# A change to a kernel

A Trainium2 kernel in raw Bass. Each change is traced through the code before it is run; then its result is given, and at the end why.

## The inputs

From the reference program:

~~~python
kernel_name = 'mk_vit_tower_d1_tok_img768_r4_37714f'
~~~

The reference program's inputs, by name, type and shape:

~~~text
x: float32 [64, 3, 112, 112]
L0_tok_ln1_g: float32 [3840]
L0_tok_ln1_b: float32 [3840]
L0_tok_w1: float32 [3840, 192]
L0_tok_b1: float32 [192]
L0_tok_ln2_g: float32 [960]
L0_tok_ln2_b: float32 [960]
L0_tok_w2: float32 [960, 192]
L0_tok_b2: float32 [192]
L0_attn_ln_g: float32 [192]
L0_attn_ln_b: float32 [192]
L0_attn_qw: float32 [192, 192]
L0_attn_qb: float32 [192]
L0_attn_kw: float32 [192, 192]
L0_attn_kb: float32 [192]
L0_attn_vw: float32 [192, 192]
L0_attn_vb: float32 [192]
L0_attn_inw: float32 [576, 192]
L0_attn_inb: float32 [576]
L0_attn_mow: float32 [192, 192]
L0_attn_mob: float32 [192]
L0_attn_ow: float32 [192, 192]
L0_attn_ob: float32 [192]
L0_ffn_norm1_w: float32 [192]
L0_ffn_norm1_b: float32 [192]
L0_ffn_qkv_w: float32 [576, 192]
L0_ffn_qkv_b: float32 [576]
L0_ffn_proj_w: float32 [192, 192]
L0_ffn_proj_b: float32 [192]
L0_ffn_norm2_w: float32 [192]
L0_ffn_norm2_b: float32 [192]
L0_ffn_w_gate: float32 [192, 8]
L0_ffn_W1: float32 [8, 192, 768]
L0_ffn_b1: float32 [8, 768]
L0_ffn_W2: float32 [8, 768, 192]
L0_ffn_b2: float32 [8, 192]
~~~

## The kernel

This version passes the check below. Parts that the changes do not touch are left out, as marked.

~~~python
from contextlib import ExitStack
import concourse.bass as bass
from concourse import mybir
F32 = mybir.dt.float32
BF16 = mybir.dt.bfloat16
I32 = mybir.dt.int32
U32 = mybir.dt.uint32
ALU = mybir.AluOpType
ACT = mybir.ActivationFunctionType
X = mybir.AxisListType.X
P = 128
B = 64
G = 7
T = G * G
D = 192
H2 = D // 2
# ... lines 17 to 20 left out
KC = CELL * CELL * CH // P
PATCH = 5 * CELL * CELL * CH
WAVE = PATCH // 4
NA = 7 * B
NB = 6 * B
# ... lines 26 to 29 left out
FRONT = 3
AH = 12
AHD = D // AH
NP = B // 2
E = 8
HID = 768
HC = HID // P
# ... lines 37 to 42 stand in the diff
UNIT_AT = [(1, 2, 16), (2, 1, 16), (3, 0, 32)]
C_ID = 0
C_MK = C_ID + P
# ... lines 46 to 49 left out
C_EPS = C_NH + 2
C_EI = C_EPS + 2
C_VAL = C_EI + E
C_ER = C_VAL + 2
# ... lines 54 to 60 stand in the diff
            if not full and not 0 <= t - lag < n:
                return None
            return (t - lag, (u - lag) % unroll, k + (u - lag) // unroll)
        return item
    first = -(-(depth - 1) // unroll)
    last = n // unroll
    for t in range(first * unroll):
        slot(at(t, t // unroll, t % unroll, False))
    with eng.Fori(first, last) as k:
        for u in range(unroll):
            slot(at(unroll * k + u, k, u, True))
    for t in range(last * unroll, n + depth - 1):
        slot(at(t, t // unroll, t % unroll, False))
class Windows:
    def __init__(self, nc, ctx, sb, sem, A, const, ones, xnT, wqkv, colg, mowT, owT, hall, base_d, h2_d, pe1, pt1, pp, s):
        self.nc, self.const, self.xnT, self.wqkv, self.colg, self.mowT, self.owT = nc, const, xnT, wqkv, colg, mowT, owT
        self.hall, self.base_d, self.h2_d, self.pe1, self.pt1, self.pp, self.s = hall, base_d, h2_d, pe1, pt1, pp, s
        own = ExitStack()
        self.stg = sb("stg", [H2 + 1, 2, 2, 3, P], to=own)
        self.qkv = sb("qkv", [P, 2, 3, 3 * D], to=own)
        self.prod = sb("prod", [P, 3, 3, D], to=own)
        self.sc = sb("sc", [P, 3, 3, WH], to=own)
        self.ex = sb("ex", [P, 3, 3, WH], to=own)
        self.mx = sb("mx", [P, 3, WH], to=own)
        self.ob = sb("ob", [P, 3, D], to=own)
        self.oT = sb("oT", [H2, 2, 3 * P], to=own)
        self.gall = sb("gall", [H2, 2, POS, B], to=own)
        self.g12 = sb("g12", [H2, 2, 15, B], to=own)
        self.accT = sb("accT", [H2, 2, 2 * TT, B], to=own)
        self.st3 = sb("st3", [H2 + 1, 2, 2, P], to=own)
        own.close()
        self.stg_set, self.stg_used, self.qkv_mm, self.qkv_out, self.qkv_free = sem("stg_set"), sem("stg_used"), sem("qkv_mm"), sem("qkv_out"), sem("qkv_free")
        self.w_sc, self.w_ex, self.w_o, self.o_T, self.o_out = sem("w_sc"), sem("w_ex"), sem("w_o"), sem("o_T"), sem("o_out")
        self.so_mm, self.so_out, self.pooled, self.gelu_set, self.acc_set = sem("so_mm"), sem("so_out"), sem("pooled"), sem("gelu_set"), sem("acc_set")
        self.st3_set, self.st3_used, self.mix_mm, self.h2_set = sem("st3_set"), sem("st3_used"), sem("mix_mm"), sem("h2_set")
    def gpsimd(self, pool):
# ... lines 97 to 99 left out
        def slot(item):
            if (it := item(0)):
                i, u, _ = it
                pool.wait_ge(self.stg_used, i + 1)
                for h in range(2):
                    src = xnT[:, h, bass.ds(FRONT + 6 * i, 6), :].rearrange("p (w s) b -> p s w b", s=3)
# ... lines 106 to 108 left out
        def mix(item):
            i, u, _ = item(0)
# ... lines 111 to 114 left out
    def tensor(self, pe):
        nc, mm = self.nc, self.nc.tensor.matmul
        pe1, pt1, pp, stg = self.pe1, self.pt1, self.pp, self.stg
        ident = self.const[:, C_ID:C_ID + P]
# ... lines 119 to 129 left out
        def slot(item):
            a, c = item(0), item(2)
            if c:
                i, u, _ = c
# ... lines 134 to 139 left out
            if a:
                i, u, _ = a
                pe.wait_ge(self.stg_set, i + 1)
                qkv(i, u, 0)
            if c:
                i, u, _ = c
# ... lines 146 to 151 left out
            if a:
                i, u, _ = a
# ... lines 154 to 157 left out
        def mix(item):
            i, u, _ = item(0)
# ... lines 160 to 165 left out
    def scalar(self, act):
        nc = self.nc
        pe1, pt1, pp, gall, colg = self.pe1, self.pt1, self.pp, self.gall, self.colg
# ... lines 169 to 174 left out
        def slot(item):
            a, b, c = item(0), item(1), item(2)
            if c:
                i, u, _ = c
# ... lines 179 to 182 left out
            if c:
                i, u, _ = c
                act.wait_ge(self.so_mm, i + 1)
                for m in range(2):
                    dst = gall[:, m, bass.ds(6 * i, 6), :].rearrange("p (w s) b -> p s w b", s=3)
# ... lines 188 to 192 left out
            if b:
                i, u, _ = b
# ... lines 195 to 202 left out
    def vector(self, dve):
        nc, v, xnT, qkv, prod = self.nc, self.nc.vector, self.xnT, self.qkv, self.prod
        dve.wait_ge(self.s["xh_out"], 25)
        for src, dst, n in ((FRONT, FRONT + 48, 15), (FRONT + 48, FRONT + 63, 3)):
# ... lines 207 to 219 left out
        def slot(item):
            if not (it := item(1)):
                return
            i, u, _ = it
# ... lines 224 to 228 left out
            sc, ex, mx = self.sc, self.ex, self.mx
# ... lines 230 to 266 left out
        def mix(item):
            i, u, _ = item(0)
            dve.wait_ge(self.mix_mm, i + 1)
            row = self.hall[:, bass.ds(i, 1), :].rearrange("p o d -> p (o d)")
            v.tensor_tensor(row, row, self.pp[:, u, 0:D], ALU.add).then_inc(self.h2_set, 1)
        run_slots(dve, TT, 1, mix)
    def sync(self, sp, bs_st, last):
        for n in range(4):
            sp.wait_ge(bs_st[n], 112)
        sp.dma_start(self.hall[:, 0:TT], self.base_d.rearrange("(i t) b d -> (t b) i d", t=2)).then_inc(self.s["base_ld"], 16)
        for g in range(5):
            sp.wait_ge(self.h2_set, 5 * g + 5)
            for q in range(2):
                dst = self.h2_d.rearrange("b (i t) d -> t b i d", t=2)[q, :, 5 * g:5 * g + 5, :]
# ... lines 281 to 296 stand in the diff
        self.st = sb("st", [P, 32], to=own)
        self.bn = sb("bn", [P, 2, 6], to=own)
        self.xh2 = sb("xh2", [P, D], to=own)
# ... lines 300 to 302 left out
        self.vbd = sb("vbd", [P, 2, 6, 2 * (AHD + 1)], to=own)
        self.pm = sb("pm", [P, AH, B], to=own)
        self.mx2 = sb("mx2", [P, AH], to=own)
# ... lines 306 to 313 stand in the diff
        self.i8 = sb("i8", [P, E], U32, to=own)
        self.idx = sb("idx", [P, 2], to=own)
# ... lines 316 to 363 stand in the diff
                g.tensor_tensor(st[:, 2:3], st[:, 1:2], eps, ALU.add)
                pool.drain()
                g.tensor_tensor(st[:, 2:3], st[:, 2:3], mhalf, ALU.pow)
# ... lines 367 to 373 left out
                g.tensor_tensor(st[:, 3:4], st[:, 3:4], mhalf, ALU.pow).then_inc(self.a_r, 1)
            if c:
                i = c[0]
                pool.wait_ge(self.c_var, i + 1)
                g.tensor_tensor(st[:, 8:9], st[:, 7:8], eps, ALU.add)
                pool.drain()
                g.tensor_tensor(st[:, 8:9], st[:, 8:9], mhalf, ALU.pow).then_inc(self.c_r, 1)
# ... lines 381 to 410 stand in the diff
        dve.wait_ge(self.s["h2_st"], 160)
        dve.drain()
        v.memset(self.pm[:], 0.0)
        v.memset(self.vbd[:], 0.0)
        dve.drain()
        v.memset(self.vbd[0:T, :, :, AHD:AHD + 1], 1.0)
        v.memset(self.vbd[B:B + T, :, :, 2 * AHD + 1:2 * AHD + 2], 1.0)
        v.memset(self.acc[:], 0.0)
# ... lines 419 to 429 stand in the diff
            return t[:, bass.ds(i, 1), :].rearrange("p o d -> p (o d)")
        def stats(src, k, bnk):
            v.bn_stats(self.bn[:, bnk], src)
# ... lines 433 to 451 stand in the diff
                    for h in range(2):
# ... lines 453 to 504 stand in the diff
                dve.drain()
                v.tensor_tensor(t[:, 1:3], self.oh[:], t[:, 0:1].to_broadcast([P, 2, E]), ALU.mult)
# ... lines 507 to 525 stand in the diff
        dve.drain()
        v.tensor_scalar(cnt256, cnt, 1 / ROWS, None, ALU.mult)
        dve.drain()
# ... lines 529 to 538 left out
        dve.drain()
        v.tensor_tensor(ge, js.unsqueeze(2).to_broadcast([P, NT, E]), cum.unsqueeze(1).to_broadcast([P, NT, E]), ALU.is_ge)
        dve.drain()
# ... lines 542 to 613 stand in the diff
                    last = f(self.xT2[0:H2, h], pt1[0:H2, 0, h * P:(h + 1) * P], ACT.Identity, bias=colg[:, h, 4:5], scale=colg[:, h, 3:4])
                last.then_inc(self.a_xT, 1)
            if n1 is not None:
                act.wait_ge(self.b_pv, n1)
                for m in range(2):
                    for e in range(2):
                        src = pp[m * B:m * B + T, 0, 256:256 + D].rearrange("p (h e d) -> p h e d", e=2, d=AHD)[:, :, e]
                        last = f(self.vbd[e * B:e * B + T, m, :, e * (AHD + 1):e * (AHD + 1) + AHD], src, ACT.Copy)
                last.then_inc(self.a_v, 1)
# ... lines 623 to 629 stand in the diff
            i, u, h = b
            act.wait_ge(self.e_T, i + 1)
            f(self.xsT[:].rearrange("p h n -> p (h n)"), pt1[0:H2, 0, :], ACT.Copy).then_inc(self.e_xT, 1)
        def hidden(item):
# ... lines 634 to 636 left out
            act.wait_ge(self.y_free, i + 1)
# ... lines 638 to 643 left out
            act.drain().then_inc(self.e_free, 1)
# ... lines 645 to 648 left out
    def tensor(self, pe):
        nc, mm, T_, pe1, pt1, pp = self.nc, self.nc.tensor.matmul, self.nc.tensor.transpose, self.pe1, self.pt1, self.pp
        ident, const = self.const[:, C_ID:C_ID + P], self.const
# ... lines 652 to 658 stand in the diff
                pe.wait_ge(self.b_on, n2)
                for m in range(2):
                    for h in range(2):
# ... lines 662 to 673 stand in the diff
                pe.wait_ge(self.a_k, n1)
                for g in range(2):
                    for m in range(2):
                        for h in range(2):
                            rows = H2 + h
                            mm(pp[0:H2, g, m * P:(m + 1) * P], self.wqk[0:rows, h, g * D + m * H2:g * D + (m + 1) * H2],
                               self.xT2[0:rows, h], start=(h == 0), stop=(h == 1))
# ... lines 681 to 686 stand in the diff
                    last = T_(pe1[:, n // 4, (n % 4) * P:(n % 4 + 1) * P], self.pm[:, 2 * n:2 * n + 2].rearrange("p h k -> p (h k)"), ident)
                last.then_inc(self.b_pT, 1)
            if n3 is not None:
                pe.wait_ge(self.c_out, n3 + 1)
                mm(pe1[:, 2, 256:256 + D], self.onT[0:H2, 0], self.wproj[0:H2, 0], start=True, stop=False)
                mm(pe1[:, 2, 256:256 + D], self.onT[:, 1], self.wproj[:, 1], start=False, stop=True).then_inc(self.c_proj, 1)
            if n5 is not None:
                pe.wait_ge(self.d_out, n5 + 1)
                for h in range(2):
                    last = mm(pe1[:, 3, 256:256 + E], self.xnT2[:, h], self.wgate[:, h], start=(h == 0), stop=(h == 1))
                last.then_inc(self.d_lg, 1)
            if n2 is not None:
                pe.wait_ge(self.b_pTo, n2 + 1)
                pe.wait_ge(self.a_v, n2 + 1)
# ... lines 701 to 705 left out
            if n0 is not None:
                pe.wait_ge(self.a_x, n0 + 1)
                pe.wait_ge(self.a_xT, n0)
# ... lines 709 to 717 stand in the diff
                pe.wait_ge(self.b_on, n2 + 1)
                pe.wait_ge(self.c_var, n2)
# ... lines 720 to 726 stand in the diff
        def expert(item):
            if (b := item(2)):
                i, u, h = b
                pe.wait_ge(self.e_xT, i + 1)
                for n in range(HC):
                    if n % 2 == 0:
                        pe.wait_ge(self.e_g, 3 * i + n // 2 + 1)
                    for m in range(2):
                        last = mm(pe1[:, n // 2, (n % 2) * ROWS:(n % 2 + 1) * ROWS], self.w1[:, u, m, n * P:(n + 1) * P], self.xsT[:, m], start=(m == 0), stop=(m == 1))
                    if n % 2:
                        last.then_inc(self.e_h, 1)
            if (a := item(1)):
                i, u, h = a
                pe.wait_ge(self.e_w[u], 48 * h + 48)
                pe.wait_ge(self.e_xT, i)
                for k in range(2):
                    for n in range(2):
                        last = T_(pt1[0:H2, 0, n * ROWS + k * P:n * ROWS + (k + 1) * P], self.xs[:, u, k, n * H2:(n + 1) * H2], ident)
                last.then_inc(self.e_T, 1)
            if (c := item(3)):
                i, u, h = c
                pe.wait_ge(self.e_g, 3 * i + 6)
                pe.wait_ge(self.e_w2[u], 32 * h + 32)
                pe.wait_ge(self.y_free, i + 1)
                for k in range(2):
                    for n in range(HC):
                        last = mm(pp[:, u, k * D:(k + 1) * D], self.hT[:, u, n, k * P:(k + 1) * P], self.w2[:, u, n], start=(n == 0), stop=(n == HC - 1))
                last.then_inc(self.e_y, 1)
        run_slots(pe, NT, 5, expert)
    def sync(self, sp):
        A, hall = self.A, self.hall
        sp.wait_ge(self.init, 2)
        for dst, src in ((self.wqk[0:H2], A["qkvT"]), (self.wqk[H2:H2 + 1, 1], A["qkvb"]), (self.wproj[0:H2], A["projT"]),
                         (self.wproj[H2:H2 + 1, 1], A["projb"]), (self.wgate[:], A["wgate"]), (self.n2[:, 0], A["n2"][0:1].to_broadcast([P, D])),
                         (self.n2[:, 1], A["n2"][1:2].to_broadcast([P, D]))):
            sp.dma_start(dst, src).then_inc(self.hw_ld, 16)
        for q in range(2):
            src = self.h2_d.rearrange("(i q) t d -> q t i d", q=2)[q, 0:T]
            for g in range(2):
                sp.dma_start(hall[q * B:q * B + T, 16 * g:16 * g + 16], src[:, 16 * g:16 * g + 16]).then_inc(self.h_ld, 16)
        sp.dma_start(self.xs_d[E * R:E * R + ROWS].rearrange("(k p) d -> p k d", k=2), self.zero[:]).then_inc(self.zero_st, 16)
        sp.wait_ge(self.meta_set, 1)
# ... lines 769 to 783 stand in the diff
            if b:
                i, u, h = b
                e = sp.value_load(self.meta[0:1, 0, bass.ds(i, 1)], min_val=0, max_val=E - 1)
# ... lines 787 to 802 stand in the diff
    with ctx:
        def sem(name):
            return ctx.enter_context(nc.semaphore(name))
        def ps(name, shape):
            return ctx.enter_context(nc.psum_tensor(name, shape, F32))
        def sb(name, shape, dt=F32, to=None):
            return (to or ctx).enter_context(nc.sbuf_tensor(name, shape, dt))
        def dram(name, shape, dt=F32):
# ... lines 811 to 818 stand in the diff
        xnT = sb("xnT", [H2, 2, FRONT + POS, B])
        wqkv = sb("wqkv", [H2 + 1, 2, 3 * D])
        colg = sb("colg", [H2, 2, 5])
# ... lines 822 to 854 left out
        pe1 = ps("pe1", [P, 4, 512])
        pt1 = ps("pt1", [P, 2, 512])
        pp = ps("pp", [P, 2, 512])
        c_ld, w_ld, w_ld2 = sem("c_ld"), sem("w_ld"), sem("w_ld2")
        ones_set = sem("ones_set")
        bias_mm, bias_out = sem("bias_mm"), sem("bias_out")
        wm_set, sum_mm, sum_out = sem("wm_set"), sem("sum_mm"), sem("sum_out")
        fold_mm, fold_out = sem("fold_mm"), sem("fold_out")
        x_ld = [sem("x_ld0"), sem("x_ld1"), sem("x_ld6")]
        raw_ld = sem("raw_ld")
        wave_set, wsq_set, sq_half, sq_free, sqs_set = sem("wave_set"), sem("wsq_set"), sem("sq_half"), sem("sq_free"), sem("sqs_set")
        tok_mm, tok_free = sem("tok_mm"), sem("tok_free")
        xh_set, xh_T, xh_out = sem("xh_set"), sem("xh_T"), sem("xh_out")
        bs_set = sem("bs_set")
        var_set, var_r = sem("var_set"), sem("var_r")
        hvar_set, hvar_r = sem("hvar_set"), sem("hvar_r")
        bs_st = [sem(f"bs_st{n}") for n in range(4)]
        NTOK = 25
# ... lines 873 to 879 stand in the diff
                return "last", 6, 14 * r + 6, 7
            i, j = (0, pos) if pos < 3 else (1, pos - 4)
# ... lines 882 to 888 left out
        def _(sp):
            sp.dma_start(const[:], A["consts"]).then_inc(c_ld, 16)
            for dst, src in ((gb[:], A["gb"]), (trow[:], A["tok_b"]), (w2[:], A["w2"])):
                sp.dma_start(dst, src).then_inc(w_ld, 16)
            for s in range(5):
                sp.dma_start(w1[:, s], A["w1"][:, s]).then_inc(w_ld, 16)
            for dst, src in ((inw[:], A["inw"]), (qkw[:], A["qkw"]), (inb[H2:H2 + 1, :], A["inb"]),
                             (colg[:], A["cols"]), (mowT[:], A["mowT"]), (owT[0:H2], A["owT"]), (owT[H2:H2 + 1, 1, :], A["ob"])):
                sp.dma_start(dst, src).then_inc(w_ld2, 16)
            def load_x(i, b):
                if b < 2:
                    sp.dma_start(xm[:, b].rearrange("p a c n -> p a (c n)"), A["xm"][bass.ds(i, 2)].rearrange("a p f -> p a f")).then_inc(x_ld[b], 16)
                else:
                    sp.dma_start(x6[:].rearrange("p a c n -> p (a c n)"), A["x6"][bass.ds(i, 1)].rearrange("a p f -> p (a f)")).then_inc(x_ld[2], 16)
# ... lines 903 to 937 left out
        def _(act):
            def squares(u, b, loads, a):
                act.wait_ge(x_ld[b], loads)
                act.wait_ge(sq_free, 2 * u + a + 1)
                src = xm[:, b, a].rearrange("p c n -> p (c n)") if b < 2 else x6[:, 2 * a:2 * a + 2].rearrange("p q c n -> p (q c n)")
# ... lines 943 to 946 left out
            def store(n, pos, r):
                _, _, t0, dt = tile_of(r, pos)
# ... lines 949 to 956 left out
            def put_T(n, pos, r):
                _, _, t0, dt = tile_of(r - 1, 6) if pos == 0 else tile_of(r, pos - 1)
                act.wait_ge(xh_T, n + 1)
                for h in range(2):
                    src = pt1[0:H2, pos % 2, h * P:(h + 1) * P].rearrange("p (t b) -> p t b", t=2)
                    for q in range(1 if dt == 1 else 2):
                        dst = xnT[:, h, bass.ds(FRONT + t0 + q * dt, 3 - dt if dt == 1 else 1), :]
# ... lines 964 to 990 left out
        def _(pool):
            nc.gpsimd.memset(ones[:], 1.0).then_inc(ones_set, 1)
            nc.gpsimd.memset(xh[:, 2], 0.0).then_inc(ones_set, 1)
            def add_squares(u, b, a):
                pool.wait_ge(sq_half, 2 * u + a + 1)
                if b < 2:
                    dst = sqs[:, b, a]
                    src = [sqt[:, c * NA:(c + 1) * NA] for c in range(KC)]
# ... lines 999 to 1234 left out
def lay_out(inputs):
# ... lines 1236 to 1330 left out
    c[:, C_VAL] = real
    c[:, C_VAL + 1] = np.where(real, 0, FAR)
    c[:, C_ER:C_ER + E] = np.arange(E) * R
# ... lines 1334 to 1339 stand in the diff
    import numpy as np
    import concourse.bacc as bacc
# ... lines 1342 to 1349 left out
~~~

## The check

Each version is built for the chip and then run in the instruction-level simulator with its race detector on. The run must end, and the outputs must be finite and agree with the reference within bounds. A version can fail by a data race, a semaphore race, a deadlock, NaN or inf, wrong values, a read of memory that it has not written, or a refusal by the build. The simulator fills memory that was never written with NaN and refuses most reads of bytes that still belong to an earlier tile.

## Change 1, to the kernel above

~~~diff
--- before.py
+++ after.py
@@ -37,6 +37,7 @@
 ROWS = 256
 NT = (2 * B * T + E * (ROWS - 1)) // ROWS
 R = B * T + ROWS
+DX = D + 1
 NROW = E * R + ROWS
 FAR = 1 << 20
 TT = (T + 1) // 2
@@ -54,7 +55,8 @@
 C_J = C_ER + E
 C_L8 = C_J + NT
 C_TRI = C_L8 + E * E
-NCONST = C_TRI + P
+C_ROW = C_TRI + P
+NCONST = C_ROW + 2 * NP
 def run_slots(eng, n, depth, slot, unroll=2):
     def at(t, k, u, full):
         def item(lag):
@@ -281,16 +283,16 @@
                 sp.dma_start(dst, self.hall[q * B:(q + 1) * B, 5 * g:5 * g + 5]).then_inc(self.s["h2_st"], 16)
         sp.wait_ge(self.s["h2_st"], 160)
 class Heads:
-    def __init__(self, nc, ctx, sb, sem, A, const, ones, colg, hall, h2_d, xs_d, ys_d, out, pe1, pt1, pp, s):
+    def __init__(self, nc, ctx, sb, sem, A, const, ones, colg, hall, h2_d, xs_d, yy_d, out, pe1, pt1, pp, s):
         self.nc, self.A, self.const, self.ones, self.colg, self.hall = nc, A, const, ones, colg, hall
-        self.h2_d, self.xs_d, self.ys_d, self.out = h2_d, xs_d, ys_d, out
+        self.h2_d, self.xs_d, self.yy_d, self.out = h2_d, xs_d, yy_d, out
         self.pe1, self.pt1, self.pp, self.s = pe1, pt1, pp, s
         self.wqk = sb("wqk", [H2 + 1, 2, 3 * D])
         self.wproj = sb("wproj", [H2 + 1, 2, D])
         self.wgate = sb("wgate", [H2, 2, E])
         self.n2 = sb("n2", [P, 2, D])
         self.gates = sb("gates", [P, NP, 2])
-        self.dest = sb("dest", [P, NP, 2], I32)
+        self.egs = sb("egs", [P, NP])
         self.meta = sb("meta", [1, 3, NT], I32)
         own = ExitStack()
         self.x2 = sb("x2", [P, NP, D], to=own)
@@ -306,8 +308,8 @@
         self.pT = sb("pT", [P, 6, P], to=own)
         self.on = sb("on", [P, D], to=own)
         self.onT = sb("onT", [H2 + 1, 2, P], to=own)
-        self.xn = sb("xn", [P, D], to=own)
-        self.xsrc = sb("xsrc", [P, D], to=own)
+        self.xn = sb("xn", [P, 2, D], to=own)
+        self.xsrc = sb("xsrc", [P, 2, 2, DX], to=own)
         self.xnT2 = sb("xnT2", [H2, 2, P], to=own)
         self.lg = sb("lg", [P, E], to=own)
         self.m8 = sb("m8", [P, E], to=own)
@@ -316,48 +318,47 @@
         self.oh = sb("oh", [P, 2, E], to=own)
         self.ohs = sb("ohs", [P, E], to=own)
         self.acc = sb("acc", [P, E], to=own)
-        self.eg = sb("eg", [P, 1], to=own)
         self.t8 = sb("t8", [P, 3, E], to=own)
         self.df = sb("df", [P, 2], to=own)
-        self.dst = sb("dst", [P, 2], I32, to=own)
-        self.zero = sb("zero", [P, 2, D], to=own)
+        self.dst = sb("dst", [P, 2, 2], I32, to=own)
+        self.zero = sb("zero", [P, 2, DX], to=own)
         self.mf = sb("mf", [P, 6, NT * E], to=own)
-        self.nf = sb("nf", [P, 5, E], to=own)
-        self.idxs = sb("idxs", [P, NP, 2], to=own)
-        self.offs = sb("offs", [P, NP * 2, E], to=own)
+        self.nf = sb("nf", [P, 4, E], to=own)
         own.close()
+        self.xdum = sb("xdum", [P, 2])
+        self.yl = sb("yl", [P, 4, 4, 2, D])
         ex = ExitStack()
         self.w1 = sb("ew1", [H2, 2, 2, HID], to=ex)
         self.b1 = sb("eb1", [P, 2, HC], to=ex)
         self.w2 = sb("ew2", [P, 2, HC, D], to=ex)
         self.b2 = sb("eb2", [P, 2, D], to=ex)
-        self.xs = sb("xs", [P, 2, 2, D], to=ex)
+        self.xs = sb("xs", [P, 2, 2, DX], to=ex)
+        self.yix = sb("yix", [P, 2, 2], I32, to=ex)
         self.xsT = sb("xsT", [H2, 2, ROWS], to=ex)
         self.hT = sb("hT", [P, 2, HC, ROWS], to=ex)
         self.ys = sb("ys", [P, 2, 2, D], to=ex)
         ex.close()
-        self.yg = sb("yg", [P, 4, 2, D], to=ctx)
-        self.di = sb("di", [P, 4, 2], I32)
         self.a_var, self.a_r, self.a_x, self.a_T, self.a_xT = sem("a_var"), sem("a_r"), sem("a_x"), sem("a_T"), sem("a_xT")
         self.a_qkv, self.a_q, self.a_v, self.a_k, self.b_s, self.b_sub = sem("a_qkv"), sem("a_q"), sem("a_v"), sem("a_k"), sem("b_s"), sem("b_sub")
         self.b_ex, self.b_pT, self.b_pTo, self.b_pv, self.b_on = sem("b_ex"), sem("b_pT"), sem("b_pTo"), sem("b_pv"), sem("b_on")
         self.c_T, self.c_out, self.c_proj, self.c_var, self.c_r = sem("c_T"), sem("c_out"), sem("c_proj"), sem("c_var"), sem("c_r")
         self.c_xn, self.c_nT, self.d_out, self.d_lg, self.d_oh = sem("c_xn"), sem("c_nT"), sem("d_out"), sem("d_lg"), sem("d_oh")
-        self.d_rank, self.d_eg, self.d_dst, self.scat, self.d_src = sem("d_rank"), sem("d_eg"), sem("d_dst"), sem("scat"), sem("d_src")
+        self.d_rank, self.d_eg, self.d_dst, self.d_src = sem("d_rank"), sem("d_eg"), sem("d_dst"), sem("d_src")
         self.h_ld, self.hw_ld, self.init, self.tot, self.meta_set = sem("h_ld"), sem("hw_ld"), sem("init"), sem("tot"), sem("meta_set")
         self.zero_st, self.e_T, self.e_xT, self.e_h, self.e_g = sem("zero_st"), sem("e_T"), sem("e_xT"), sem("e_h"), sem("e_g")
-        self.e_y, self.e_out, self.e_free, self.y_free, self.g_free = sem("e_y"), sem("e_out"), sem("e_free"), sem("y_free"), sem("g_free")
-        self.o_st, self.res_set = sem("o_st"), sem("res_set")
+        self.e_y, self.e_out, self.e_free, self.y_free, self.yl_set = sem("e_y"), sem("e_out"), sem("e_free"), sem("y_free"), sem("yl_set")
+        self.o_st, self.res_set, self.d_lgo, self.xs_used, self.o_set = sem("o_st"), sem("res_set"), sem("d_lgo"), sem("xs_used"), sem("o_set")
+        self.scat = [sem("scat0"), sem("scat1")]
         self.e_w = [sem("e_w0"), sem("e_w1")]
         self.e_w2 = [sem("e_w20"), sem("e_w21")]
         self.e_st = [sem("e_st0"), sem("e_st1")]
-        self.gat = [sem(f"gat{n}") for n in range(4)]
+        self.y_ld = [sem(f"y_ld{n}") for n in range(4)]
     def gpsimd(self, pool):
         nc, st, g = self.nc, self.st, self.nc.gpsimd
         pool.wait_ge(self.init, 2)
         eps, mhalf = self.const[:, C_EPS:C_EPS + 1], self.const[:, C_NH:C_NH + 1]
         def slot(item):
-            a, c, d = item(0), item(3), item(5)
+            a, c, d = item(0), item(3), item(6)
             if a:
                 i = a[0]
                 pool.wait_ge(self.a_var, i + 1)
@@ -381,30 +382,32 @@
                 rows = [t[:, bass.ds(i, 1), :].rearrange("p o d -> p (o d)") for t in (self.hall, self.x2)]
                 g.tensor_tensor(rows[0], rows[0], rows[1], ALU.add).then_inc(self.res_set, 1)
             if d:
-                i = d[0]
+                i, u, _ = d
                 pool.wait_ge(self.d_src, i + 1)
                 pool.wait_ge(self.d_dst, i + 1)
-                at = self.dest[:, bass.ds(i, 1), :].rearrange("p o k -> p (o k)")
-                g.tensor_copy(self.dst[:], at)
+                g.tensor_copy(self.xsrc[:, u, :, D:DX], self.const[:, C_ROW:C_ROW + 2 * NP].rearrange("p (i k) -> p i k", k=2)[:, bass.ds(i, 1), :].rearrange("p o k -> p k o"))
                 pool.drain()
                 for k in range(2):
-                    g.indirect_dma_start(self.xs_d[:, :], bass.IndirectOffsetOnAxis(ap=self.dst[:, k:k + 1], axis=0),
-                                         self.xsrc[:], None, bounds_check=E * R - 1, oob_is_err=False).then_inc(self.scat, 16)
-        run_slots(pool, NP, 6, slot, unroll=1)
-        pool.wait_ge(self.meta_set, 1)
-        pool.wait_ge(self.e_st[0], NT // 2 * 16)
-        pool.wait_ge(self.e_st[1], NT // 2 * 16)
-        def gather(item):
-            i, u, _ = item(0)
-            pool.wait_ge(self.g_free, i + 1)
-            at = self.dest[:, bass.ds(i, 1), :].rearrange("p o k -> p (o k)")
-            g.tensor_copy(self.di[:, u], at)
-            pool.drain()
-            for k in range(2):
-                g.indirect_dma_start(self.yg[:, u, k], None, self.ys_d[:, :],
-                                     bass.IndirectOffsetOnAxis(ap=self.di[:, u, k:k + 1], axis=0),
-                                     bounds_check=NT * ROWS - 1, oob_is_err=False).then_inc(self.gat[u], 16)
-        run_slots(pool, NP, 1, gather, unroll=4)
+                    g.indirect_dma_start(self.xs_d[:, :], bass.IndirectOffsetOnAxis(ap=self.dst[:, u, k:k + 1], axis=0),
+                                         self.xsrc[:, u, k], None, bounds_check=E * R - 1, oob_is_err=False).then_inc(self.scat[u], 16)
+        run_slots(pool, NP, 7, slot)
+        held = self.xdum[:, 0:1], self.xdum[:, 1:2]
+        def expert(item):
+            if (a := item(4)):
+                i, u, _ = a
+                pool.wait_ge(self.e_out, i + 1)
+                g.tensor_tensor(held[0], held[1], held[1], ALU.add)
+                pool.drain()
+                for k in range(2):
+                    g.indirect_dma_start(self.yy_d[:, :], bass.IndirectOffsetOnAxis(ap=self.yix[:, u, k:k + 1], axis=0),
+                                         self.ys[:, u, k], None, bounds_check=2 * NP * P - 1, oob_is_err=False).then_inc(self.e_st[u], 16)
+            if (b := item(2)):
+                i, u, h = b
+                pool.wait_ge(self.e_w[u], 48 * h + 48)
+                pool.wait_ge(self.e_st[u], 32 * h)
+                g.tensor_tensor(held[0], held[1], held[1], ALU.add)
+                g.tensor_copy(self.yix[:, u], self.xs[:, u, :, D:DX].rearrange("p k o -> p (k o)")).then_inc(self.xs_used, 1)
+        run_slots(pool, NT, 5, expert)
     def vector(self, dve):
         nc, v, st, const, hall, x2 = self.nc, self.nc.vector, self.st, self.const, self.hall, self.x2
         pe1, pp = self.pe1, self.pp
@@ -419,11 +422,15 @@
         v.memset(self.xT2[H2:H2 + 1, 1], 1.0)
         v.memset(self.onT[H2:H2 + 1, 1], 1.0)
         v.memset(self.zero[:], 0.0)
+        v.memset(self.xdum[:], 0.0)
         v.memset(hall[:], 0.0)
+        dve.drain()
+        v.memset(self.zero[:, :, D:DX], float(FAR))
         dve.drain().then_inc(self.init, 2)
         dve.drain().then_inc(self.e_free, 2)
         dve.drain().then_inc(self.y_free, 2)
         dve.drain().then_inc(self.e_g, 3)
+        dve.drain().then_inc(self.xs_used, 2)
         dve.wait_ge(self.h_ld, 64)
         dve.wait_ge(self.hw_ld, 16 * 7)
         def row(t, i):
@@ -433,19 +440,55 @@
             dve.drain()
             v.bn_aggr(st[:, k:k + 2], self.bn[:, bnk])
         def slot(item):
-            n0, n1, n2, n3, n4, n5 = (item(lag) and item(lag)[0] for lag in range(6))
-            dve.drain()
+            n0, n1, n2, n3, n4, n6 = (item(lag) and item(lag)[0] for lag in (0, 1, 2, 3, 4, 6))
+            if n4 is not None:
+                xn = self.xn[:, item(4)[1]]
+            lg = self.lg
+            dve.drain()
+            if n6 is not None:
+                dve.wait_ge(self.d_lg, n6 + 1)
+                v.tensor_copy(lg[:], pe1[:, 3, 256:256 + E]).then_inc(self.d_lgo, 1)
+            if n4 is not None:
+                dve.wait_ge(self.c_r, n4 + 1)
+                dve.wait_ge(self.d_src, n4)
+                v.tensor_scalar(xn, row(x2, n4), st[:, 6:7], st[:, 8:9], ALU.subtract, ALU.mult)
+            dve.drain()
+            if n6 is not None:
+                v.max(self.m8[:], lg[:])
+            if n4 is not None:
+                v.tensor_tensor(xn, xn, self.n2[:, 0], ALU.mult)
+            dve.drain()
+            if n6 is not None:
+                v.max_index(self.i8[:], self.m8[:], lg[:])
+                dve.wait_ge(self.d_eg, n6)
+                v.tensor_tensor(st[:, 12:13], self.m8[:, 1:2], self.m8[:, 0:1], ALU.subtract)
+            if n4 is not None:
+                v.tensor_tensor(xn, xn, self.n2[:, 1], ALU.add).then_inc(self.c_xn, 1)
+            if n0 is not None:
+                v.bn_stats(self.bn[:, 0], row(hall, n0))
+            dve.drain()
+            if n6 is not None:
+                v.tensor_copy(self.idx[:], self.i8[:, 0:2])
+            if n0 is not None:
+                v.bn_aggr(st[:, 0:2], self.bn[:, 0]).then_inc(self.a_var, 1)
             if n2 is not None:
                 dve.wait_ge(self.b_s, n2 + 1)
                 sc = pe1[:, 0:2, 0:6 * T].rearrange("p n (h k) -> p n h k", h=6)
                 v.tensor_reduce(self.mx2[:].rearrange("p (n h) -> p n h", n=2), sc, X, ALU.max)
-                dve.drain()
+            dve.drain()
+            if n2 is not None:
                 v.tensor_tensor(self.pm[:].rearrange("p (n h) k -> p n h k", n=2)[:, :, :, 0:T], sc,
                                 self.mx2[:].rearrange("p (n h) -> p n h", n=2).unsqueeze(3).to_broadcast([P, 2, 6, T]),
                                 ALU.subtract).then_inc(self.b_sub, 1)
+            if n6 is not None:
+                for k in range(2):
+                    v.tensor_scalar(self.oh[:, k], const[:, C_EI:C_EI + E], self.idx[:, k:k + 1], const[:, C_VAL:C_VAL + 1],
+                                    ALU.is_equal, ALU.mult)
+                dve.drain()
+                v.tensor_tensor(self.ohs[:], self.oh[:, 0], self.oh[:, 1], ALU.add).then_inc(self.d_oh, 1)
             if n0 is not None:
-                stats(row(hall, n0), 0, 0)
-                dve.drain().then_inc(self.a_var, 1)
+                dve.wait_ge(self.a_r, n0 + 1)
+                v.tensor_scalar(row(x2, n0), row(hall, n0), st[:, 0:1], st[:, 2:3], ALU.subtract, ALU.mult)
             if n1 is not None:
                 dve.wait_ge(self.a_qkv, n1 + 1)
                 for m in range(2):
@@ -453,52 +496,26 @@
                         k = pp[0:H2, 1, h * P + m * B:h * P + m * B + T].unsqueeze(1).to_broadcast([H2, 6, T])
                         last = v.tensor_tensor(self.kbd[:, m, h], k, const[0:H2, C_KM:C_KM + 6].unsqueeze(2).to_broadcast([H2, 6, T]), ALU.mult)
                 last.then_inc(self.a_k, 1)
+            dve.drain()
             if n0 is not None:
-                dve.wait_ge(self.a_r, n0 + 1)
-                v.tensor_scalar(row(x2, n0), row(hall, n0), st[:, 0:1], st[:, 2:3], ALU.subtract, ALU.mult)
-                dve.drain()
                 v.tensor_scalar(self.xh2[:], row(x2, n0), st[:, 3:4], None, ALU.mult).then_inc(self.a_x, 1)
-            if n4 is not None:
-                dve.wait_ge(self.c_r, n4 + 1)
-                dve.wait_ge(self.c_nT, n4)
-                dve.wait_ge(self.d_src, n4)
-                v.tensor_scalar(self.xn[:], row(x2, n4), st[:, 6:7], st[:, 8:9], ALU.subtract, ALU.mult)
-                dve.drain()
-                v.tensor_tensor(self.xn[:], self.xn[:], self.n2[:, 0], ALU.mult)
-                dve.drain()
-                v.tensor_tensor(self.xn[:], self.xn[:], self.n2[:, 1], ALU.add).then_inc(self.c_xn, 1)
             if n3 is not None:
                 dve.wait_ge(self.c_proj, n3 + 1)
                 v.tensor_tensor(row(x2, n3), row(x2, n3), pe1[:, 2, 256:256 + D], ALU.add)
                 dve.drain()
-                stats(row(x2, n3), 6, 1)
-                dve.drain().then_inc(self.c_var, 1)
-            if n5 is not None:
-                dve.wait_ge(self.d_lg, n5 + 1)
-                v.tensor_copy(self.lg[:], pe1[:, 3, 256:256 + E])
-                dve.drain()
-                v.max(self.m8[:], self.lg[:])
-                dve.drain()
-                v.max_index(self.i8[:], self.m8[:], self.lg[:])
-                v.tensor_tensor(st[:, 12:13], self.m8[:, 1:2], self.m8[:, 0:1], ALU.subtract)
-                dve.drain()
-                v.tensor_copy(self.idx[:], self.i8[:, 0:2])
-                v.tensor_copy(row(self.idxs, n5), self.i8[:, 0:2])
-                dve.drain()
-                for k in range(2):
-                    v.tensor_scalar(self.oh[:, k], const[:, C_EI:C_EI + E], self.idx[:, k:k + 1], const[:, C_VAL:C_VAL + 1],
-                                    ALU.is_equal, ALU.mult)
-                dve.drain()
-                v.tensor_tensor(self.ohs[:], self.oh[:, 0], self.oh[:, 1], ALU.add).then_inc(self.d_oh, 1)
+                v.bn_stats(self.bn[:, 1], row(x2, n3))
+            o = pe1[:, 1, 0:AH * (AHD + 1)].rearrange("p (h d) -> p h d", h=AH)
             if n2 is not None:
                 dve.wait_ge(self.b_pv, n2 + 1)
-                o = pe1[:, 1, 0:AH * (AHD + 1)].rearrange("p (h d) -> p h d", h=AH)
                 v.reciprocal(self.mx2[:], o[:, :, AHD:AHD + 1].rearrange("p h o -> p (h o)"))
-                dve.drain()
+            dve.drain()
+            if n2 is not None:
                 v.tensor_tensor(self.on[:].rearrange("p (h d) -> p h d", h=AH), o[:, :, 0:AHD],
                                 self.mx2[:].unsqueeze(2).to_broadcast([P, AH, AHD]), ALU.mult).then_inc(self.b_on, 1)
-            if n5 is not None:
-                dve.wait_ge(self.d_rank, n5 + 1)
+            if n3 is not None:
+                v.bn_aggr(st[:, 6:8], self.bn[:, 1]).then_inc(self.c_var, 1)
+            if n6 is not None:
+                dve.wait_ge(self.d_rank, n6 + 1)
                 t = self.t8
                 v.tensor_tensor(t[:, 0], self.pt1[:, 1, 0:E], const[:, C_ER:C_ER + E], ALU.add)
                 v.tensor_tensor(self.acc[:], self.acc[:], self.ohs[:], ALU.add)
@@ -507,19 +524,12 @@
                 dve.drain()
                 v.tensor_reduce(self.df[:], t[:, 1:3], X, ALU.add)
                 dve.drain()
-                v.tensor_scalar(row(self.dest, n5), self.df[:], const[:, C_VAL + 1:C_VAL + 2], None, ALU.add).then_inc(self.d_dst, 1)
-                dve.wait_ge(self.d_eg, n5 + 1)
-                v.tensor_scalar(st[:, 13:14], self.eg[:], 1.0, None, ALU.add)
-                dve.drain()
-                g1, g2 = (self.gates[:, bass.ds(n5, 1), k:k + 1].rearrange("p o k -> p (o k)") for k in range(2))
-                v.reciprocal(g1, st[:, 13:14])
-                dve.drain()
-                v.tensor_tensor(g2, g1, self.eg[:], ALU.mult)
-        run_slots(dve, NP, 6, slot, unroll=1)
+                v.tensor_scalar(self.dst[:, item(6)[1]], self.df[:], const[:, C_VAL + 1:C_VAL + 2], None, ALU.add).then_inc(self.d_dst, 1)
+        run_slots(dve, NP, 7, slot)
         dve.drain().then_inc(self.tot, 1)
         dve.wait_ge(self.tot, 2)
         nf, mf = self.nf, self.mf
-        cnt, cnt256, nt, cum, off = (nf[:, n] for n in range(5))
+        cnt, cnt256, nt, cum = (nf[:, n] for n in range(4))
         ge = mf[:, 0].rearrange("p (j e) -> p j e", e=E)
         js, ers = const[:, C_J:C_J + NT], const[:, C_ER:C_ER + E]
         v.tensor_copy(cnt, pe1[:, 3, 0:E])
@@ -542,72 +552,75 @@
         te, tl = mf[:, 3, 0:NT], mf[:, 4, 0:NT]
         v.tensor_reduce(te, ge, X, ALU.add)
         v.tensor_tensor(mf[:, 5].rearrange("p (j e) -> p j e", e=E), ge, nt.unsqueeze(1).to_broadcast([P, NT, E]), ALU.mult)
-        v.tensor_tensor(off, cum, nt, ALU.subtract)
         dve.drain()
         v.tensor_reduce(tl, mf[:, 5].rearrange("p (j e) -> p j e", e=E), X, ALU.add)
-        v.scalar_tensor_tensor(off, off, float(ROWS), ers, ALU.mult, ALU.subtract)
-        v.tensor_tensor(self.offs[:], self.idxs[:].rearrange("p i k -> p (i k)").unsqueeze(2).to_broadcast([P, 2 * NP, E]),
-                        const[:, C_EI:C_EI + E].unsqueeze(1).to_broadcast([P, 2 * NP, E]), ALU.is_equal)
         dve.drain()
         v.tensor_tensor(tl, js, tl, ALU.subtract)
-        v.tensor_tensor(self.offs[:], self.offs[:], off.unsqueeze(1).to_broadcast([P, 2 * NP, E]), ALU.mult)
         dve.drain()
         v.tensor_scalar(tl, tl, float(ROWS), None, ALU.mult)
-        v.tensor_reduce(self.idxs[:].rearrange("p i k -> p (i k)"), self.offs[:], X, ALU.add)
         dve.drain()
         v.scalar_tensor_tensor(tl, te, float(R), tl, ALU.mult, ALU.add)
         dve.drain()
         v.tensor_scalar(self.meta[:, 0], te[0:1], float(E - 1), None, ALU.min)
         v.tensor_scalar(self.meta[:, 1], tl[0:1], float(E * R), None, ALU.min)
         v.tensor_tensor(self.meta[:, 2, 0:E], cnt[0:1], ers[0:1], ALU.add)
-        dve.wait_ge(self.scat, 32 * NP)
-        v.tensor_tensor(self.dest[:], self.dest[:], self.idxs[:], ALU.add)
         dve.drain().then_inc(self.meta_set, 1)
+        dve.wait_ge(self.d_eg, NP)
+        g1, g2 = self.gates[:, :, 0], self.gates[:, :, 1]
+        v.tensor_scalar(g1, self.egs[:], 1.0, None, ALU.add)
+        dve.drain()
+        v.reciprocal(g1, g1)
+        dve.drain()
+        v.tensor_tensor(g2, g1, self.egs[:], ALU.mult)
+        for n in range(2):
+            dve.wait_ge(self.scat[n], 16 * NP)
+        v.memset(self.yl[:], 0.0).then_inc(self.yl_set, 1)
         def expert(item):
             if not (c := item(3)):
                 return
             i, u, h = c
             dve.wait_ge(self.e_y, i + 1)
             dve.wait_ge(self.e_w2[u], 32 * h + 32)
-            dve.wait_ge(self.e_st[u], 16 * h)
+            dve.wait_ge(self.e_st[u], 32 * h)
             v.tensor_tensor(self.ys[:, u], pp[:, u, 0:2 * D].rearrange("p (k d) -> p k d", k=2),
                             self.b2[:, u:u + 1, :].to_broadcast([P, 2, D]), ALU.add).then_inc(self.e_out, 1)
             dve.drain().then_inc(self.y_free, 1)
         run_slots(dve, NT, 5, expert)
         dve.wait_ge(self.res_set, NP)
-        v.memset(self.yg[:], 0.0).then_inc(self.g_free, 4)
-        def combine(item):
-            i, u, h = item(0)
-            dve.wait_ge(self.gat[u], 32 * h + 32)
+        for n in range(NP // 4):
+            dve.wait_ge(self.y_ld[n % 4], 32 * (n // 4) + 32)
             for k in range(2):
-                v.scalar_tensor_tensor(row(hall, i), self.yg[:, u, k], self.gates[:, bass.ds(i, 1), k:k + 1].rearrange("p o k -> p (o k)"),
-                                       row(hall, i), ALU.mult, ALU.add)
-                dve.drain()
-            dve.drain().then_inc(self.g_free, 1)
-        run_slots(dve, NP, 1, combine, unroll=4)
+                for i in range(4):
+                    m = 4 * n + i
+                    v.scalar_tensor_tensor(hall[:, m], self.yl[:, n % 4, i, k], self.gates[:, m, k:k + 1], hall[:, m], ALU.mult, ALU.add)
+                dve.drain()
+            dve.drain().then_inc(self.o_set, 1)
     def scalar(self, act):
         nc, f, pe1, pt1, pp, colg = self.nc, self.nc.scalar.activation, self.pe1, self.pt1, self.pp, self.colg
         act.wait_ge(self.init, 2)
         def slot(item):
-            n0, n1, n2, n5 = (item(lag) and item(lag)[0] for lag in (0, 1, 2, 5))
+            n0, n1, n2, n5, n6 = (item(lag) and item(lag)[0] for lag in (0, 1, 2, 5, 6))
             if n5 is not None:
-                act.wait_ge(self.c_nT, n5 + 1)
-                f(self.xnT2[:], pe1[0:H2, 3, 0:2 * P].rearrange("p (h n) -> p h n", h=2), ACT.Copy).then_inc(self.d_out, 1)
+                u = item(5)[1]
+                act.wait_ge(self.c_xn, n5 + 1)
+                act.wait_ge(self.scat[u], 32 * item(5)[2])
+                f(self.xsrc[:, u, :, 0:D], self.xn[:, u:u + 1].to_broadcast([P, 2, D]), ACT.Copy).then_inc(self.d_src, 1)
             if n2 is not None:
                 act.wait_ge(self.b_sub, n2 + 1)
                 f(self.pm[:, :, 0:T], self.pm[:, :, 0:T], ACT.Exp, scale=AHD ** -0.5).then_inc(self.b_ex, 1)
             if n1 is not None:
                 act.wait_ge(self.a_qkv, n1 + 1)
                 f(self.qT[:], pp[0:H2, 0, 0:2 * P].rearrange("p (h n) -> p h n", h=2), ACT.Copy).then_inc(self.a_q, 1)
+            if n5 is not None:
+                act.wait_ge(self.c_nT, n5 + 1)
+                f(self.xnT2[:], pe1[0:H2, 3, 0:2 * P].rearrange("p (h n) -> p h n", h=2), ACT.Copy).then_inc(self.d_out, 1)
             if n2 is not None:
                 act.wait_ge(self.b_pT, n2 + 1)
                 f(self.pT[:, 0:4].rearrange("p h n -> p (h n)"), pe1[:, 0], ACT.Copy)
                 f(self.pT[:, 4:6].rearrange("p h n -> p (h n)"), pe1[:, 1, 0:2 * P], ACT.Copy).then_inc(self.b_pTo, 1)
-            if n5 is not None:
-                act.wait_ge(self.scat, 32 * n5)
-                f(self.xsrc[:], self.xn[:], ACT.Copy).then_inc(self.d_src, 1)
-                act.wait_ge(self.d_oh, n5 + 1)
-                f(self.eg[:], self.st[:, 12:13], ACT.Exp).then_inc(self.d_eg, 1)
+            if n6 is not None:
+                act.wait_ge(self.d_oh, n6 + 1)
+                f(self.egs[:, bass.ds(n6, 1)], self.st[:, 12:13], ACT.Exp).then_inc(self.d_eg, 1)
             if n0 is not None:
                 act.wait_ge(self.a_T, n0 + 1)
                 for h in range(2):
@@ -623,7 +636,7 @@
             if n2 is not None:
                 act.wait_ge(self.c_T, n2 + 1)
                 f(self.onT[0:H2], pe1[0:H2, 2, 0:2 * P].rearrange("p (h n) -> p h n", h=2), ACT.Copy).then_inc(self.c_out, 1)
-        run_slots(act, NP, 6, slot, unroll=1)
+        run_slots(act, NP, 7, slot)
         def expert(item):
             if not (b := item(1)):
                 return
@@ -652,7 +665,7 @@
         pe.wait_ge(self.init, 2)
         pe.wait_ge(self.hw_ld, 16 * 7)
         def slot(item):
-            n0, n1, n2, n3, n5 = (item(lag) and item(lag)[0] for lag in (0, 1, 2, 3, 5))
+            n0, n1, n2, n3, n5, n6 = (item(lag) and item(lag)[0] for lag in (0, 1, 2, 3, 5, 6))
             if n2 is not None:
                 pe.wait_ge(self.a_q, n2 + 1)
                 pe.wait_ge(self.a_k, n2 + 1)
@@ -662,12 +675,6 @@
                         last = mm(pe1[m * B:(m + 1) * B, h, 0:6 * T], self.qT[:, h, m * B:(m + 1) * B],
                                   self.kbd[:, m, h].rearrange("p h k -> p (h k)"), start=True, stop=True)
                 last.then_inc(self.b_s, 1)
-            if n5 is not None:
-                pe.wait_ge(self.c_xn, n5 + 1)
-                pe.wait_ge(self.d_oh, n5)
-                for h in range(2):
-                    last = T_(pe1[0:H2, 3, h * P:(h + 1) * P], self.xn[:, h * H2:(h + 1) * H2], ident)
-                last.then_inc(self.c_nT, 1)
             if n1 is not None:
                 pe.wait_ge(self.a_xT, n1 + 1)
                 pe.wait_ge(self.a_v, n1)
@@ -681,6 +688,12 @@
                 for h in range(2):
                     last = mm(pp[:, 0, 256:256 + D], self.xT2[0:H2 + h, h], self.wqk[0:H2 + h, h, 2 * D:3 * D], start=(h == 0), stop=(h == 1))
                 last.then_inc(self.a_qkv, 1)
+            if n5 is not None:
+                pe.wait_ge(self.c_xn, n5 + 1)
+                pe.wait_ge(self.d_lgo, n5)
+                for h in range(2):
+                    last = T_(pe1[0:H2, 3, h * P:(h + 1) * P], self.xn[:, item(5)[1], h * H2:(h + 1) * H2], ident)
+                last.then_inc(self.c_nT, 1)
             if n2 is not None:
                 pe.wait_ge(self.b_ex, n2 + 1)
                 for n in range(6):
@@ -709,9 +722,9 @@
                 for h in range(2):
                     last = T_(pt1[0:H2, 0, h * P:(h + 1) * P], self.xh2[:, h * H2:(h + 1) * H2], ident)
                 last.then_inc(self.a_T, 1)
-            if n5 is not None:
-                pe.wait_ge(self.d_oh, n5 + 1)
-                pe.wait_ge(self.d_dst, n5)
+            if n6 is not None:
+                pe.wait_ge(self.d_oh, n6 + 1)
+                pe.wait_ge(self.d_dst, n6)
                 mm(pt1[:, 1, 0:E], self.ones[:], self.acc[:], start=True, stop=False)
                 mm(pt1[:, 1, 0:E], const[:, C_TRI:C_TRI + P], self.ohs[:], start=False, stop=True).then_inc(self.d_rank, 1)
             if n2 is not None:
@@ -720,7 +733,7 @@
                 for h in range(2):
                     last = T_(pe1[0:H2, 2, h * P:(h + 1) * P], self.on[:, h * H2:(h + 1) * H2], ident)
                 last.then_inc(self.c_T, 1)
-        run_slots(pe, NP, 6, slot, unroll=1)
+        run_slots(pe, NP, 7, slot)
         pe.wait_ge(self.tot, 1)
         mm(pe1[:, 3, 0:E], self.ones[:], self.acc[:], start=True, stop=True).then_inc(self.tot, 1)
         pe.wait_ge(self.meta_set, 1)
@@ -769,15 +782,17 @@
         for e in range(E):
             at = sp.value_load(self.meta[0:1, 2, e:e + 1], min_val=0, max_val=E * R - ROWS)
             sp.dma_start(self.xs_d[bass.ds(at, ROWS)].rearrange("(k p) d -> p k d", k=2), self.zero[:]).then_inc(self.zero_st, 16)
-        sp.wait_ge(self.scat, 32 * NP)
+        for n in range(2):
+            sp.wait_ge(self.scat[n], 16 * NP)
         sp.wait_ge(self.zero_st, 16 * (E + 1))
         def slot(item):
-            a, b, c = item(0), item(1), item(4)
+            a, b = item(0), item(1)
             if a:
                 i, u, h = a
                 e = sp.value_load(self.meta[0:1, 0, bass.ds(i, 1)], min_val=0, max_val=E - 1)
                 at = sp.value_load(self.meta[0:1, 1, bass.ds(i, 1)], min_val=0, max_val=E * R)
                 sp.wait_ge(self.e_free, i + 1)
+                sp.wait_ge(self.xs_used, i + 1)
                 sp.dma_start(self.w1[:, u], A["W1"][bass.ds(e, 1)].rearrange("e p h f -> p (e h) f")).then_inc(self.e_w[u], 16)
                 sp.dma_start(self.b1[:, u], A["b1"][bass.ds(e, 1)].rearrange("e p c -> p (e c)")).then_inc(self.e_w[u], 16)
                 sp.dma_start(self.xs[:, u], self.xs_d[bass.ds(at, ROWS)].rearrange("(k p) d -> p k d", k=2)).then_inc(self.e_w[u], 16)
@@ -787,16 +802,23 @@
                 sp.wait_ge(self.y_free, i + 1)
                 sp.dma_start(self.w2[:, u], A["W2"][bass.ds(e, 1)].rearrange("e p c d -> p (e c) d")).then_inc(self.e_w2[u], 16)
                 sp.dma_start(self.b2[:, u], A["b2"][bass.ds(e, 1)].to_broadcast([P, D])).then_inc(self.e_w2[u], 16)
-            if c:
-                i, u, h = c
-                sp.wait_ge(self.e_out, i + 1)
-                sp.dma_start(self.ys_d[bass.ds(i * ROWS, ROWS)].rearrange("(k p) d -> p k d", k=2), self.ys[:, u]).then_inc(self.e_st[u], 16)
-        run_slots(sp, NT, 5, slot)
-        for g in range(8):
-            sp.wait_ge(self.g_free, 4 * g + 8)
+        run_slots(sp, NT, 2, slot)
+        sp.wait_ge(self.yl_set, 1)
+        for n in range(2):
+            sp.wait_ge(self.e_st[n], NT // 2 * 32)
+        def load(n):
             for q in range(2):
-                dst = self.out.rearrange("(i q) t d -> q t i d", q=2)[q, :, 4 * g:4 * g + 4]
-                sp.dma_start(dst, hall[q * B:q * B + T, 4 * g:4 * g + 4]).then_inc(self.o_st, 16)
+                src = self.yy_d.rearrange("(i q t k) d -> q t i k d", q=2, t=B, k=2)[q, 0:T, 4 * n:4 * n + 4]
+                sp.dma_start(self.yl[q * B:q * B + T, n % 4], src).then_inc(self.y_ld[n % 4], 16)
+        for n in range(4):
+            load(n)
+        for n in range(NP // 4):
+            sp.wait_ge(self.o_set, n + 1)
+            for q in range(2):
+                dst = self.out.rearrange("(i q) t d -> q t i d", q=2)[q, :, 4 * n:4 * n + 4]
+                sp.dma_start(dst, hall[q * B:q * B + T, 4 * n:4 * n + 4]).then_inc(self.o_st, 16)
+            if n + 4 < NP // 4:
+                load(n + 4)
         sp.wait_ge(self.o_st, 256)
 def build(nc, A, out, stop=99):
     ctx = ExitStack()
@@ -811,8 +833,8 @@
             return nc.dram_tensor(name, shape, dt, kind="Internal").ap()
         base_d = dram("base_d", [2 * TT, B, D])
         h2_d = dram("h2_d", [B, 2 * TT, D])
-        xs_d = dram("xs_d", [NROW, D])
-        ys_d = dram("ys_d", [NT * ROWS, D])
+        xs_d = dram("xs_d", [NROW, DX])
+        yy_d = dram("yy_d", [NP * P * 2, D])
         const = sb("const", [P, NCONST])
         ones = sb("ones", [P, P])
         ident = const[:, C_ID:C_ID + P]
@@ -873,7 +895,7 @@
         s = {"xh_out": xh_out, "tok_free": tok_free, "base_ld": sem("base_ld"), "h2_st": sem("h2_st")}
         hall = sb("hall", [P, NP, D])
         wins = Windows(nc, ctx, sb, sem, A, const, ones, xnT, wqkv, colg, mowT, owT, hall, base_d, h2_d, pe1, pt1, pp, s) if stop >= 2 else None
-        heads = Heads(nc, ctx, sb, sem, A, const, ones, colg, hall, h2_d, xs_d, ys_d, out, pe1, pt1, pp, s) if stop >= 4 else None
+        heads = Heads(nc, ctx, sb, sem, A, const, ones, colg, hall, h2_d, xs_d, yy_d, out, pe1, pt1, pp, s) if stop >= 4 else None
         block = ctx.enter_context(nc.Block())
         def tile_of(r, pos):
             if pos == 3:
@@ -1334,6 +1356,7 @@
     c[:, C_J:C_J + NT] = np.arange(NT)
     c[:, C_L8:C_L8 + E * E] = (np.arange(E)[:, None] >= np.arange(E)[None]).reshape(-1)
     c[:, C_TRI:C_TRI + P] = p[:, None] < p[None]
+    c[:, C_ROW:] = (2 * (P * np.arange(NP)[None, :, None] + p[:, None, None]) + np.arange(2)).reshape(P, -1)
     g["consts"] = c
     return g
 def kernel(**inputs):
~~~

### Trace

1. Hunks in order.
- Constants: `DX = D + 1`, and `C_ROW` with 2*NP columns. NT = 8312//256 = 32, NP = 32, R = 3392.
- Heads: `ys_d` becomes `yy_d`; `dest` goes and `egs` comes; `xn`, `xsrc`, `dst` gain a slot dimension; `zero`, `xs` widen to DX. `xdum`, `yl` are allocated after `own.close()` and before `ex`. `scat` splits by parity; `y_ld`, `d_lgo`, `xs_used`, `o_set`, `yl_set` are new.
- gpsimd: scatter moves to lag 6, the gather goes, and a new expert loop scatters results.
- vector: the slot is reordered, routing moves to lag 6, gate arithmetic moves behind `meta_set`, and combine goes in groups of four.
- scalar, tensor: lags 5 and 6 split; `egs` is filled per item.
- sync: `scat` waits are split, stores become loads of `yl`.
- build, lay_out: DRAM shapes and the row constants.

2. Row numbers. `c[:, C_ROW:]` holds 2*(128*i + p) + k, at most 8191, exact in fp32. The bounds check `2 * NP * P - 1` = 8191 fits `yy_d`. The source view rearranged "p o k -> p k o" is [P,2,1], matching `xsrc[:, u, :, D:DX]`. Padding rows carry FAR from `zero`, written after a drain that follows its memset to 0, so they are skipped. The load reads `(q t k)` with t = B: row (i*128 + q*64 + t)*2 + k. The numbering agrees.

3. May slot u of `xsrc` be rewritten under its scatter? Act waits `scat[u] >= 32 * item(5)[2]`; item 6 has count 3, so 96, the full total of items 0, 2, 4. The column write by Pool follows `d_src` of the same item. Those two lines close it.

4. `dst[:, u]` has no `scat` wait of its own on DVE. Item 8 at slot 14: DVE waits `d_lg >= 9`; that matmul follows `d_out` of item 8, which Act issues after its wait `scat[0] >= 128`, covering items 0 to 6. Ordered through Act and PE.

5. `xn[u]` lost `dve.wait_ge(self.c_nT, n4)`. Writing item 8 in slot 12 follows `d_lg >= 7`; the logits of item 6 follow its transposes, and `d_src >= 8` covers Act's copies. Ordered.

6. PSUM bank 3: transposes of n5 wait `d_lgo, n5`, so DVE's copy of the previous logits is over; the logits matmul waits `d_out`, so Act's read is over. Bank 2: `c_T` waits `c_var, n2`, which fires after DVE's read of the projection. Banks 0 and 1 keep `b_sub`, `b_ex`, `b_pTo`, `b_on`.

7. Deadlock inside a middle slot t: DVE needs, among others, `c_r` of t-4 (Pool slot t-1), `d_src` of t-5 (Act's first act in slot t), `b_s`, `a_r`, `a_qkv`, then `c_proj`, `b_pv`, `d_rank`. PE reaches `c_nT` with `c_xn` from slot t-1 and `d_lgo` from the head of DVE's slot. Act releases `d_out` before waiting `b_pT`. No cycle appears.

8. DVE reads after writes: lg, max, max_index, idx each have a drain between; `bn_aggr` follows `bn_stats` across a drain; `mx2` is drained before its reuse by reciprocal. `st[:, 12:13]` waits `d_eg, n6` before rewriting. Act's read of that cell for item n6 comes after `d_oh, n6 + 1`.

9. Expert loop. Load 2 needs `xs_used >= 3`: two from DVE, one from Pool's copy of item 0. Pool slot t issues the scatter of t-4, then waits `e_st[u] >= 32 * h` for item t-2, exactly the scatters before it, then overwrites `yix`. DVE's `ys` write uses the same count. Each parity ends at 512, as `NT // 2 * 32`. Item t-4's result needs no load later than t-1, so there is no cycle.

10. `meta_set` now comes before the `scat` wait. Zero stores start at e*R + cnt while scatters land at ranks below cnt; the bytes are disjoint. SP still waits both `scat` totals and `zero_st` before it loads experts, which protects `xsrc`, `dst` and `zero`.

11. Reused bytes. `own.close()` frees the bytes of x2, 32*192*4 = 24576 bytes from O, and of `st`, 128 bytes from O+24576. `xdum` takes 8 bytes at O, and `yl`, 4*4*2*192*4 = 24576 bytes, follows; `ew1` comes next. Packed tightly, `ew1` begins at st byte 8, and with 32-byte rounding at st byte 32. Its slot 0 spans 6144 bytes on 96 partitions. `st[:, 12:13]` is bytes 48 to 51 of `st`, so it lies under `ew1[:, 0]` in both cases. Rounding to 64 would put it under `yl` instead; the allocator's rounding is not printed.

12. Who reads that cell last? Act in slot 37: `f(self.egs[:, bass.ds(n6, 1)], self.st[:, 12:13], ACT.Exp)` for n6 = 31, then `d_eg` becomes 32. The first load, `sp.dma_start(self.w1[:, u], ...)` for item 0, must come after that.

13. SP's last waits before it are `meta_set >= 1`, `scat[0]` and `scat[1] >= 512`, `zero_st`, `e_free >= 1`, `xs_used >= 1`.
- `meta_set`: DVE in slot 37 waits only `d_eg, n6` = 31, then `d_rank`, then `tot`. `dve.wait_ge(self.d_eg, NP)` now stands after the `meta_set` increment. The removed code waited `d_eg, n5 + 1` within the slot.
- `tot`: PE in slot 37 needs `d_oh` and `d_dst` only.
- `scat`: Pool's item 31 needs `d_src >= 32`, from Act's slot 36, and `d_dst`.
- `e_free` and `xs_used` are met by DVE's initial increments.
None is preceded by Act's last exp, so nothing orders the DMA write of the weights against that read.

14. Does `yl` have the same gap? Its memset comes after `d_eg, NP` and both `scat` waits, and Pool's adds reading x2 are drained before the last scatter. It is ordered. `xdum` holds finite x2 leftovers and its result is unused.

15. Combine: `y_ld[n % 4]` counts 32 per round; `load(n + 4)` follows `o_set >= n + 1`, incremented on a drain. `res_set` guards hall. These close.

16. Weighing: the routing chain and the counts hold. The fault found is the unordered pair on `st[:, 12:13]`: Act's final exp against the first `ew1` load, opened by moving the `d_eg` wait behind `meta_set`. In time the exp probably runs far earlier, so values would survive; a detector that follows waits should report it, provided the rounding puts the cell under `ew1`. The forecast is a data race.

Verdict before the run: it fails with a data race (chance of passing: 36 in 100).

### Result

The version failed with a data race.

~~~text
RaceCondition: Single-core race (core 0)
WRITE(ew1) without proper synchronization with prior op READ(st) which is Activation instruction #646, but this WRITE is only synchronized with Activation instructions through #645. The current op is SDMA packets on HWDGE queue of SP (qSPDynamicHW) engines 0,1,2,3,4,5,6,7,8,9,10,11,12,13,14,15 (#80 on engine 0).
Prior Instruction I-1290 : ACT Activation wait:S[d_oh]>=32 out=[dt.float32@egs_set+31:[[32, 128], [1, 1]]] in=[dt.float32@st_set+12:[[32, 128], [1, 1]], 0, 1, 0] func=ActivationFunctionType.Exp  update:S[d_eg]++1
Current Instruction I-325 :  SP DMACopy out=[dt.float32@ew1_set:[[3072, 96], [1, 1536]], R64[SP_bcreg0_lo:SP_bcreg0_hi]] in=[dt.float32@in_W1_set:R[SP_tmp_323][[1536, 96], [1, 1536]], R64[SP_bcreg0_lo:SP_bcreg0_hi]] queue=qSPDynamicHW mode=Copy oob_is_err=True cce_op=AluOpType.bypass single_packet=False ant_dge_precooked=True  update:S[e_w0]+=16
~~~

## Why change 1 failed

Another version passed the same check. Against the failing version (the hunks that bear on the fault; 9 others are left out):

~~~diff
--- before.py
+++ after.py
@@ -785,6 +789,7 @@
         for n in range(2):
             sp.wait_ge(self.scat[n], 16 * NP)
         sp.wait_ge(self.zero_st, 16 * (E + 1))
+        sp.wait_ge(self.d_eg, NP)
         def slot(item):
             a, b = item(0), item(1)
             if a:
~~~

`ew1` reuses bytes of `st`, freed by `own.close()`. In slot 37 Act runs `f(self.egs[:, bass.ds(n6, 1)], self.st[:, 12:13], ACT.Exp)` for item 31 and raises `d_eg` to 32: the message's READ, waiting `d_oh` >= 32. SP's first `sp.dma_start(self.w1[:, u], ...)` is the WRITE.

Before it SP waits `meta_set`, both `scat` totals, `zero_st`, `e_free` and `xs_used`. Act's last step behind these is item 30's exp, its last instruction in slot 36, which raises `d_eg` to 31. DVE waits `self.d_eg, n6` = 31, and its `dve.wait_ge(self.d_eg, NP)` comes after `meta_set`. So the write is synchronised through Activation #645, one short of #646.

The starting kernel waited `dve.wait_ge(self.d_eg, n5 + 1)` inside the slot, before `tot` and `meta_set`.

The repair's `sp.wait_ge(self.d_eg, NP)` makes SP wait for all 32 exps; this cures the race.

The rule is the Trainium skill's overview: engines run in parallel and synchronise only through semaphores. On a chip the pair is equally unordered; a late exp would read weights and spoil item 31's gates. The exp likely runs first, as the loads trail several more waits; not run.

The trace in hindsight. Steps 11 to 13 decided it: the overlay of `ew1` on `st[:, 12:13]`, then the missing order after Act's last exp.

Step 13 has a false word: "DVE in slot 37 waits only `d_eg, n6` = 31, then `d_rank`, then `tot`". DVE first waits `self.d_lg, n6 + 1` = 32. That leads back to Act's slot 36, so the conclusion stands.

Step 11 rested on the unprinted rounding; the message settles that `ew1` covers the cell.

Step 14 let `xdum` be read while it holds "finite x2 leftovers", without testing the check's refusal of bytes that belong to an earlier tile. The race stopped the run first, so that doubt stays open; not run.

To carry over. When a wait moves behind the signal that releases later work, check for each buffer reusing freed bytes whether the new writer's waits still cover the old tile's last reader, down to the final item.
